# A change to a kernel

A Trainium2 kernel in raw Bass. Each change is traced through the code before it is run; then its result is given, and at the end why.

## The inputs

From the reference program:

~~~python
kernel_name = 'mk_macaron_d1_jaxref_r8_2dbc9f'
~~~

The reference program's inputs, by name, type and shape:

~~~text
L0_attn_q: float32 [2, 512, 512]
L0_attn_w_qkv: float32 [6144, 512]
L0_attn_w_dense: float32 [512, 4096]
L0_ffn_gate_w: float32 [16, 512]
L0_ffn_w_gate_up: float32 [16, 256, 512]
L0_ffn_w_down: float32 [16, 512, 128]
L0_ffn_shared_w_gate_up: float32 [1024, 512]
L0_ffn_shared_w_down: float32 [512, 512]
~~~

## The kernel

This version passes the check below. Parts that the changes do not touch are left out, as marked.

~~~python
from contextlib import ExitStack
from collections import namedtuple
import concourse.bass as bass
from concourse import mybir
F32 = mybir.dt.float32
F32R = mybir.dt.float32r
U32 = mybir.dt.uint32
I32 = mybir.dt.int32
ALU = mybir.AluOpType
ACT = mybir.ActivationFunctionType
AX_X = mybir.AxisListType.X
P = 128
BATCH, SEQ, HID = 2, 512, 512
TOK = BATCH * SEQ
TT = TOK // P
HC = HID // P
NEXP, INTER = 16, 128
NSH = 4
HALF = TT // BATCH
SLOTS = NSH * BATCH
BEFORE = 4
TILES = (2 * TOK + NEXP * (P - 1)) // P
# ... lines 23 to 28 left out
EARLY = (1, 8)
# ... lines 30 to 33 left out
KV, G, D = 8, 4, 128
ST = SEQ // P
SCORE_SCALE = float(D) ** -0.5
MASKED = -1.0e30
EPS = 1e-5
# ... lines 39 to 44 stand in the diff
        def sb(name, shape, dt, stack=keep):
            return stack.enter_context(nc.sbuf_tensor(name, shape, dt))
        def pair(name, shape, stack=keep):
            return [sb(f"{name}_hi", shape, F32R, stack), sb(f"{name}_lo", shape, F32R, stack)]
        def sem(name):
            return keep.enter_context(nc.semaphore(name))
        def sems(prefix, names):
            return namedtuple("Sems", names)(*[sem(f"{prefix}_{n}") for n in names.split()])
        bank = [keep.enter_context(nc.psum_tensor(f"bank{i}", [P, 512], F32)) for i in range(8)]
# ... lines 54 to 56 left out
        gw_raw = sb("gw_raw", [P, HC, NEXP], F32)
        gw = sb("gw", [P, HC, 2, NEXP], F32R)
# ... lines 59 to 73 left out
        rows = sb("rows", [P, TT, 2], U32)
# ... lines 75 to 84 left out
                scores = sb("logits", [P, TT, NEXP], F32, sub)
# ... lines 86 to 92 left out
                chosen = sb("chosen", [P, TT, NEXP], F32R, sub)
# ... lines 94 to 114 left out
        with ExitStack() as st:
            raw_q = sb("raw_q", [P, G, HC, D], F32, st)
            raw_kv = sb("raw_kv", [P, 2, HC, D], F32, st)
# ... lines 118 to 135 stand in the diff
            q_first = sb("q_first", [P, P], F32, st)
            k_first = [sb(f"k_first{b}", [P, P], F32, st) for b in range(2)]
            v_last = [sb(f"v_last{b}", [P, D], F32, st) for b in range(2)]
            pT_last = sb("pT_last", [P, P], F32, st)
# ... lines 140 to 145 stand in the diff
        consts = sems("consts", "mem ident below earlier counts fold ranks zero causal0 causal")
        NORMS = 3
# ... lines 148 to 155 stand in the diff
               for n in range(2)]
        tile_part = sems("tile_part", "front_hi front_lo front_mm back_hi back_lo x_lo")
        gathered = [sem(f"gathered{t}") for t in range(TT)]
# ... lines 159 to 165 stand in the diff
                return
            eng.wait_ge(s, value)
        ones_f = experts[:, (NEXP - 1) * FW + HID:(NEXP - 1) * FW + HID + P]
        below_f = experts[:, (NEXP - 1) * FW + HID + P:(NEXP - 1) * FW + HID + 2 * P]
        block = keep.enter_context(nc.Block())
# ... lines 171 to 191 left out
        def exists(s, first, last):
            return first <= s <= last if isinstance(s, int) else True
        def att_slots(eng, slot):
# ... lines 195 to 199 left out
            for k in range(8 + 1):
                slot(KV - 1, k)
# ... lines 202 to 210 stand in the diff
            return r if isinstance(u, int) and u >= UNITS - G else among[r]
        XPOS = (None, 2, 4, 6)
        def first_cuts(cut, first=0, last=2 + G):
            flat = "p c d -> p (c d)"
            for n, (w, raw) in enumerate([(wks, raw_kv[:, 0]), (wvs, raw_kv[:, 1])]
                                         + [(wqs[r], raw_q[:, r]) for r in range(G)]):
                if first <= n < last:
# ... lines 218 to 228 stand in the diff
                    cut(wvs[0][:].rearrange(flat), wvs[1][:].rearrange(flat), raw_kv[:, 1].rearrange(flat), base + 2)
# ... lines 230 to 236 stand in the diff
            def load_x(pair_at):
                s = (loaded.x0, loaded.x1, loaded.x2, loaded.x3)[pair_at]
                part = slice(2 * pair_at, 2 * pair_at + 2)
                sp.dma_start(x[:, part, :], xv[:, part, :]).then_inc(s, 16)
# ... lines 241 to 254 left out
            def feed_forward(n):
# ... lines 256 to 261 left out
                if n == 0:
                    load_x(2)
                    load_x(3)
# ... lines 265 to 276 stand in the diff
                    if n == 0 and e == 4:
                        load_shared(n, 2)
                    load_expert(e)
                if n == 1:
# ... lines 281 to 287 stand in the diff
                for k in range(4):
                    load_tile(n, 0, k)
                left = range(NEXP // 2 + EARLY[n], NEXP)
# ... lines 291 to 311 left out
                for k in range(TILES % 4):
                    if k == TILES % 4 - 2:
                        sp.wait_ge(moe[n].gu_mm, TILES)
# ... lines 315 to 317 left out
            sp.wait_ge(moe[0].y_mm, TILES)
            sp.dma_start(raw_kv[:], wkv[0]).then_inc(loaded.kv, 16)
# ... lines 320 to 331 stand in the diff
                sp.wait_ge(ffn[1].added, HALF * BEFORE + t + 1)
                sp.dma_start(out[t * P:(t + 1) * P, :], x[:, t, :]).then_inc(stored, 16)
            sp.wait_ge(stored, TT * 16)
        @block.gpsimd
        def _(pool):
# ... lines 337 to 364 left out
            def routed(n):
# ... lines 366 to 379 left out
                at, _ = places(pool, 0)
# ... lines 381 to 383 left out
            def feed_forward(n):
                if n == 1:
# ... lines 386 to 392 stand in the diff
                            out=x_rows, out_offset=bass.IndirectOffsetOnAxis(ap=rows[:, t, m:m + 1], axis=0),
                            in_=xn[:, t, :], in_offset=None).then_inc(route[n].scattered, 16)
# ... lines 395 to 407 left out
            def slot(g, k):
                u = 8 * g + k
                r = k % 4
                if exists(u, 0, UNITS - 1):
                    for i in (3, 2, 0, 1):
                        if i == 3:
                            wait(pool, att.inv, u + 1)
# ... lines 415 to 421 stand in the diff
            feed_forward(0)
# ... lines 423 to 426 left out
            nc.gpsimd.affine_select(out=causal[:, 384:512], in_=causal[:, 384:512], compare_op=ALU.is_ge, fill=MASKED,
                                    base=0, pattern=[[-1, P]], channel_multiplier=1).then_inc(consts.causal, 1)
# ... lines 429 to 431 left out
        def _(act):
            def roots(n, h):
                act.wait_ge(norm[n].var, h + 1)
                part = slice(HALF * h, HALF * h + HALF)
                nc.scalar.activation(root[:, part], rvar[:, part], ACT.Sqrt).then_inc(norm[n].root, 1)
            def turned_norm(n, h):
                for t in range(HALF * h, HALF * h + HALF):
                    act.wait_ge(norm[n].transposed, t + 1)
                    nc.scalar.activation(xnT[0][:, :, t * P:(t + 1) * P],
                                         bank[norm_bank(n, t)][:].rearrange("p (c t) -> p c t", c=HC),
                                         ACT.Copy).then_inc(norm[n].hi, 1)
# ... lines 443 to 526 left out
            def attention():
                def high_parts(g, k):
# ... lines 529 to 531 left out
                        act.wait_ge(att.proj_mm, PROJ_AHEAD + 7 * (2 * g) + XPOS[2] + 1)
# ... lines 533 to 542 stand in the diff
                        wait(act, att.pv_mm, u)
                    if n == 2:
                        nc.scalar.activation(pT_last[:], bank[b][:, hi_col - lo_col:hi_col - lo_col + P], ACT.Copy)
                    nc.scalar.activation(pT[0][:, lo_col:hi_col], bank[b][:, 0:hi_col - lo_col],
                                         ACT.Copy).then_inc(att.t_hi, 1)
# ... lines 548 to 557 left out
                def slot(g, k):
# ... lines 559 to 566 left out
                    if exists(u, 0, UNITS - 1):
                        for n, i in enumerate((3, 2, 0, 1)):
                            act.wait_ge(att.masked, 4 * u + n + 1)
# ... lines 570 to 575 stand in the diff
                        act.wait_ge(att.proj_mm, PROJ_AHEAD + 2)
                        key(1)
                    elif exists(u, 0, UNITS - 2):
                        turns = XPOS[1] if isinstance(u, int) and u == 1 else qpos(u, r)
# ... lines 580 to 589 stand in the diff
                            key(1 - b)
# ... lines 591 to 598 left out
                nc.scalar.activation(vT[:], bank[3][:], ACT.Copy).then_inc(att.v_first, 1)
                act.wait_ge(att.proj_mm, 3)
                query(bank[1])
                roots(1, 1)
                act.wait_ge(att.proj_mm, PROJ_AHEAD + 1)
# ... lines 604 to 620 stand in the diff
                shared(n, 0, 1)
# ... lines 622 to 647 left out
        def _(dve):
            def statistics(n, h):
                s = norm[n]
                part = slice(HALF * h, HALF * h + HALF)
                count = [(2 * HALF + 5) * (n * BATCH + h)]
                def then(ins):
                    count[0] += 1
                    ins.then_inc(norm_chain, 1)
                    dve.wait_ge(norm_chain, count[0])
# ... lines 657 to 663 stand in the diff
                    nc.vector.bn_stats(stats[:, t, :], x[:, t, :]).then_inc(norm_chain, 1)
                    count[0] += 1
                for t in range(HALF * h, HALF * h + HALF):
                    dve.wait_ge(norm_chain, count[0] - HALF + 1 + t % HALF)
                    nc.vector.bn_aggr(mv[:, t, :], stats[:, t, :]).then_inc(norm_chain, 1)
                count[0] += HALF
                dve.wait_ge(norm_chain, count[0])
                then(nc.vector.tensor_scalar(veps[:, part], mv[:, part, 1], EPS, None, ALU.add))
                nc.vector.reciprocal(rvar[:, part], veps[:, part]).then_inc(s.var, 1)
                return then
            def scaled(n, h, then):
                s = norm[n]
                part = slice(HALF * h, HALF * h + HALF)
                dve.wait_ge(s.root, h + 1)
                then(nc.vector.tensor_tensor(newt[:, part], root[:, part], root[:, part], ALU.mult))
                then(nc.vector.tensor_tensor(newt[:, part], newt[:, part], veps[:, part], ALU.mult))
                then(nc.vector.tensor_scalar(newt[:, part], newt[:, part], -0.5, 1.5, ALU.mult, ALU.add))
                then(nc.vector.tensor_tensor(rstd[:, part], newt[:, part], root[:, part], ALU.mult))
                for t in range(HALF * h, HALF * h + HALF):
                    nc.vector.tensor_scalar(xn[:, t, :], x[:, t, :], mv[:, t, 0:1], rstd[:, t:t + 1], ALU.subtract,
                                            ALU.mult).then_inc(s.mul, 1)
            def normalise(n, h):
                scaled(n, h, statistics(n, h))
            def turned_norm(n, h):
                s = norm[n]
                for t in range(HALF * h, HALF * h + HALF):
                    dve.wait_ge(s.hi, t + 1)
                    nc.vector.tensor_tensor(xnT[1][:, :, t * P:(t + 1) * P],
                                            bank[norm_bank(n, t)][:].rearrange("p (c t) -> p c t", c=HC),
                                            xnT[0][:, :, t * P:(t + 1) * P].bitcast(F32),
                                            ALU.subtract).then_inc(s.lo, 1)
# ... lines 695 to 778 left out
            def low(n, s):
                f = ffn[n]
                dve.wait_ge(f.act_hi, s + 1)
                nc.vector.tensor_tensor(ab_of(s)[1][:], sg[s % 2][:], ab_of(s)[0][:].bitcast(F32),
                                        ALU.subtract).then_inc(f.act_lo, 1)
# ... lines 784 to 831 left out
            def combine(n, t):
                for m in range(2):
                    for tile in (t, t + 1):
# ... lines 835 to 838 left out
                        nc.vector.scalar_tensor_tensor(out=x[:, tile, :], in0=yg[:, tile, m, :],
                                                       scalar=wtop[:, tile, m:m + 1], in1=x[:, tile, :],
                                                       op0=ALU.mult, op1=ALU.add).then_inc(moe[n].added, 1)
            def attention():
                def turned_lo(u, n, lo_col, hi_col, b):
                    dve.wait_ge(att.t_hi, 3 * u + n + 1)
                    nc.vector.tensor_tensor(pT[1][:, lo_col:hi_col], bank[b][:, 0:hi_col - lo_col],
# ... lines 846 to 851 stand in the diff
                    if exists(u, 0, UNITS - 1):
                        for n, (i, bk, c) in enumerate(((3, 3, 0), (2, 4, 0), (0, 4, 384), (1, 5, 0))):
# ... lines 854 to 856 left out
                            w = P * (i + 1)
# ... lines 858 to 866 stand in the diff
                    if exists(u, 1, UNITS):
                        turned_lo(u - 1, 2, COL[2], COL[3], 6)
                    if isinstance(u, int) and u == 0:
# ... lines 870 to 872 left out
                        low(kT[1][1][:], bank[0][:], kT[1][0][:], att.proj_out)
                    elif exists(u, 0, UNITS - 2):
# ... lines 875 to 888 stand in the diff
                            low(kT[1 - b][1][:], bank[0][:], kT[1 - b][0][:], att.proj_out)
                        if r == 2:
                            dve.wait_ge(att.proj_mm, PROJ_AHEAD + 7 * quad + XPOS[2] + 1)
# ... lines 892 to 904 left out
                nc.vector.tensor_tensor(vv[0][1][:, 0:3, :].rearrange("p c d -> p (c d)"), bank[0][:, 0:3 * P],
                                        vv[0][0][:, 0:3, :].bitcast(F32).rearrange("p c d -> p (c d)"),
# ... lines 907 to 916 stand in the diff
                    turned_norm(2 * n, 0)
# ... lines 918 to 926 stand in the diff
# ... lines 927 to 960 left out
        def _(pe):
            def turn_norm(n, h):
                if n == 0:
                    pe.wait_ge(consts.ident, 1)
                for t in range(HALF * h, HALF * h + HALF):
                    pe.wait_ge(norm[n].mul, t + 1)
                    if n != 1:
                        wait(pe, norm[n].lo, t - 3)
                    for c in range(HC):
                        last = nc.tensor.transpose(bank[norm_bank(n, t)][:, c * P:(c + 1) * P], xn[:, t, c * P:(c + 1) * P],
                                                   ident[:])
# ... lines 972 to 978 stand in the diff
                    for c in range(HC):
                        nc.tensor.matmul(bank[1 + 2 * b][0:2 * NEXP, :], gw[:, c].rearrange("p a e -> p (a e)"),
# ... lines 981 to 993 left out
            def first_gate_up(n):
                f = ffn[n]
                for m, (a, b) in enumerate(PARTS):
                    if m == 0:
                        pe.wait_ge(f.gu_hi, 1)
                        pe.wait_ge(norm[2 * n].hi, HALF)
                    elif m == 1:
                        pe.wait_ge(norm[2 * n].lo, HALF)
                    else:
# ... lines 1003 to 1009 stand in the diff
                        if m == 2:
                            last.then_inc(done, 1)
# ... lines 1012 to 1111 left out
            def attention():
# ... lines 1113 to 1126 left out
                def turn(par, j, b, at):
                    for i in range(j, ST):
# ... lines 1129 to 1151 stand in the diff
                    before = PROJ_AHEAD + 7 * quad
                    if exists(u, 0, UNITS - 1):
                        if isinstance(u, int) and u == 0:
                            pe.wait_ge(att.v_first, 1)
# ... lines 1156 to 1160 left out
                        for n, (bk, tiles) in enumerate(((3, ((3, 0),)), (4, ((2, 0), (0, 384))), (5, ((1, 0),)))):
# ... lines 1162 to 1164 left out
                            for i, c in tiles:
# ... lines 1166 to 1169 left out
                                for m, (a, z) in enumerate(PARTS):
# ... lines 1171 to 1202 stand in the diff
                            if j == ST - 1:
# ... lines 1204 to 1206 left out
                            for m, (a, z) in enumerate(PARTS):
                                last = nc.tensor.matmul(bank[1][:, j * P:SEQ], vv[bu][a][:, j, :],
                                                        pT[z][:, COL[j]:COL[j] + SEQ - j * P],
                                                        start=(j == 0 and m == 0), stop=False,
                                                        skip_group_check=True)
                        last.then_inc(att.pv_mm, 1)
                    if r and exists(u, 2, UNITS - 5):
# ... lines 1214 to 1220 stand in the diff
                        if r == 3:
                            turn_value(at)
                pe.wait_ge(norm[1].lo, HALF)
                pe.wait_ge(att.w_lo, 1)
# ... lines 1225 to 1227 left out
                pe.wait_ge(att.w_lo, 3)
                project(wqs[0], 0, 0, bank[1])
                pe.wait_ge(att.w_lo, 4)
                project(wqs[1], 0, 0, bank[2])
                pe.wait_ge(att.v_first, 1)
# ... lines 1233 to 1241 stand in the diff
            def feed_forward(n):
# ... lines 1243 to 1288 left out
    return dict(x=q.reshape(TOK, HID), ffn_w=ffn_w, gate_w=gate_w, wq=wq, wkv=wkv, wd=wd)
# ... lines 1290 to 1305 left out
~~~

## The check

Each version is built for the chip and then run in the instruction-level simulator with its race detector on. The run must end, and the outputs must be finite and agree with the reference within bounds. A version can fail by a data race, a semaphore race, a deadlock, NaN or inf, wrong values, a read of memory that it has not written, or a refusal by the build. The simulator fills memory that was never written with NaN and refuses most reads of bytes that still belong to an earlier tile.

## Change 1, to the kernel above

~~~diff
--- before.py
+++ after.py
@@ -39,6 +39,17 @@
 TRI = [P * i * (i + 1) // 2 for i in range(ST + 1)]
 COL = [0, 512, 896, 1152]
 PARTS = ((0, 0), (0, 1), (1, 0))
+PRODUCTS = ("a11", "s2", "s3", "a22", "a12", "s1", "s4")
+WEIGHT = {"a11": "b11", "s2": "t2", "s3": "t3", "a22": "t4", "a12": "b21", "s1": "t1", "s4": "b22"}
+BLOCK = {"a11": (0, 0), "s2": (0, 1), "s3": (1, 1), "a22": (1, 0), "a12": (0, 0), "s1": (1, 1), "s4": (0, 1)}
+FRESH = ("a11", "a12", "s1")
+NP = len(PRODUCTS)
+LEFT = ("a11", "a12", "a22", "s3", "s1", "s2", "s4")
+RIGHT = ("b11", "t3", "t1", "t2", "t4", "b21", "b22")
+SUMS = ("s3", "s1", "s2", "s4")
+DONE = (-8, -7, -5, -3, -1, 0, 2, 4)
+LAST = ("a11", "a12", "s2", "s1", "s3", "s4", "a22")
+LAST_BANK = {"a11": 3, "s2": 3, "s3": 3, "a22": 3, "a12": 0, "s1": 2, "s4": 2}
 def build(nc, x_in, ffn_w, gate_w, wq, wkv, wd, out):
     keep = ExitStack()
     with keep:
@@ -118,18 +129,30 @@
             raw_d = sb("raw_d", [P, G, HID], F32, st)
             with ExitStack() as sub:
                 yg = sb("yg", [P, TT, 2, HID], F32, sub)
-            oT = [[None] * G, [pair(f"oT1_{r}", [P, SEQ], st) for r in range(G)]]
-            pT = pair("pT", [P, TRI[ST]], st)
+            left1 = {i: pair(f"left1_{i}", [P, 2 * P], st) for i in PRODUCTS}
+            first_o = sb("first_o", [P, SEQ], F32, st)
+            pT = pair("pT", [P, COL[ST - 1]], st)
+            o_diff = sb("o_diff", [P, 2 * P], F32, st)
             sp_ = [sb(f"scores{p}", [P, TRI[ST]], F32, st) for p in range(2)]
             wqs = [pair(f"wqs{r}", [P, HC, D], st) for r in range(G)]
             wks = pair("wks", [P, HC, D], st)
             wvs = pair("wvs", [P, HC, D], st)
-            wds = [pair(f"wds{r}", [P, HID], st) for r in range(G)]
+            right = {i: pair(f"right_{i}", [P, 2, HID // 2], st) for i in ("b11", "t2", "t3", "t1")}
             kT = [pair("kT0", [P, SEQ], st), None]
             qT = pair("qT", [P, SEQ], st)
             kT[1] = pair("kT1", [P, SEQ], st)
-            oT[0][G - 1] = pair(f"oT0_{G - 1}", [P, SEQ], st)
-            oT[0][:G - 1] = [pair(f"oT0_{r}", [P, SEQ], st) for r in range(G - 1)]
+            left0 = [{}, {}]
+            def left_block(i, parities):
+                block = pair(f"left0_{i}_{len(parities)}{parities[0]}", [P, 2 * P], st)
+                for b in parities:
+                    left0[b][i] = block
+            for i in ("a22", "s3"):
+                left_block(i, (0, 1))
+            for i in ("a12", "s1", "s4"):
+                left_block(i, (0,))
+            for i in ("a11", "s2"):
+                left_block(i, (0, 1))
+            left_block("a12", (1,))
             vT = sb("vT", [P, SEQ], F32, st)
             vv = [pair(f"vv{b}", [P, ST, D], st) for b in range(2)]
             causal = sb("causal", [P, 512], F32, st)
@@ -140,6 +163,12 @@
             nmax = [sb(f"nmax{p}", [P, ST], F32, st) for p in range(2)]
             psumr = [sb(f"psumr{p}", [P, ST], F32, st) for p in range(2)]
             pinv = [sb(f"pinv{p}", [P, ST], F32, st) for p in range(2)]
+            for i in ("t4", "b21", "b22"):
+                right[i] = pair(f"right_{i}", [P, 2, HID // 2], st)
+            for i in ("s1", "s4"):
+                left_block(i, (1,))
+            raw_b = {f"b{j + 1}{c + 1}": raw_d[:, j::2, c * (HID // 2):(c + 1) * (HID // 2)] for j in range(2) for c in range(2)}
+            raw_b |= dict(t1=raw_b["b11"], t3=raw_b["b12"], t2=raw_b["b11"], t4=raw_b["b11"])
         x_rows = nc.dram_tensor("x_rows", [TILES * P, HID], F32).ap()
         y_rows = nc.dram_tensor("y_rows", [TILES * P, HID], F32).ap()
         loaded = sems("loaded", "x0 x1 x2 x3 gate q kv d")
@@ -148,8 +177,9 @@
         norm = [sems(f"norm{n}", "var root mul transposed hi lo") for n in range(NORMS)]
         norm_chain = sem("norm_chain")
         raw_loaded = [sem(f"raw_loaded{p}") for p in range(2)]
-        route = [sems(f"route{n}", "gate_hi gate_lo logits out turned sub exp chain chosen ranked table rows cleared scattered")
+        route = [sems(f"route{n}", "logits out turned sub exp chain chosen ranked table rows scattered")
                  for n in range(2)]
+        once = sems("once", "gate_hi gate_lo cleared")
         ffn = [sems(f"ffn{n}", "gu_hi gu_lo dn_hi dn_lo g_mm u_mm silu mul act_hi act_lo d_mm added")
                for n in range(2)]
         moe = [sems(f"moe{n}", "weights x_mm x_out gu_mm silu mul h_mm h_out y_mm y_out added")
@@ -159,7 +189,7 @@
         tile_in = [sem(f"tile_in{k}") for k in range(RING)]
         tile_out = [sem(f"tile_out{k}") for k in range(RING)]
         att = sems("att", "w_hi w_lo proj_mm proj_hi proj_out s_mm masked exp inv normed t_mm t_hi t_lo "
-                          "pv_mm pv_hi pv_lo o_mm added v_first")
+                          "pv_mm o_mm added v_first left_hi left_lo left_sum right_hi right_lo right_sum")
         stored = sem("stored")
         def wait(eng, s, value):
             if isinstance(value, int) and value <= 0:
@@ -202,9 +232,38 @@
         def att_tail(slot, first, last):
             for k in range(8 + first, 8 + last + 1):
                 slot(KV - 1, k)
-        def o_bank(u):
-            return bank[(0, 1, 2, 3)[u - UNITS - 1] if isinstance(u, int) and u > UNITS else 2]
         UNITS = KV * BATCH * G
+        def products(g, k):
+            u = 8 * g + k
+            if isinstance(u, int) and u > UNITS:
+                done = NP * (2 * KV - 1)
+                if u == UNITS + 1:
+                    return [(i, done + LAST.index(i), bank[LAST_BANK[i]]) for i in LAST]
+                return []
+            if not exists(u, 5, UNITS):
+                return []
+            first = 2 * ((k - 5) % 4)
+            done = 2 * NP * (g + k // 8) + DONE[k % 8]
+            return [(i, done + n, bank[0 if isinstance(u, int) and u >= UNITS - 1 and i in ("s1", "s4") else 2])
+                    for n, i in enumerate(PRODUCTS[first:first + 2])]
+        def quad_of(g, k):
+            return 2 * g + (k - 5) // 4
+        def left(i, head_pair, b):
+            return left1[i] if head_pair else left0[b][i]
+        def last_read(i, g, k, head_pair):
+            quad = 2 * g + (k - 1) // 4
+            b = (k - 1) // 4 % 2
+            back = 1 if head_pair or left0[0][i] is left0[1][i] else 2
+            return NP * (quad - back) + PRODUCTS.index(i) + 1
+        def evacuated(g, k):
+            quad, r = 2 * g + k // 4, k % 4
+            if r == 0:
+                return att.left_lo, 2 * NP * (quad - 1) + NP + 1
+            if r == 1:
+                return att.left_sum, 2 * len(SUMS) * quad
+            if r == 2:
+                return att.left_lo, 2 * NP * quad + 1
+            return att.left_sum, 2 * len(SUMS) * quad + len(SUMS)
         PROJ_AHEAD = 4
         QPOS = (0, 1, 3, 5)
         def qpos(u, r, among=QPOS):
@@ -218,11 +277,7 @@
                     cut(w[0][:].rearrange(flat), w[1][:].rearrange(flat), raw.rearrange(flat), n + 1)
         def cuts(g, k, cut):
             flat = "p c d -> p (c d)"
-            base = 6 + 10 * g
-            if k == 4:
-                for r in range(G):
-                    n = base + 3 + r if exists(8 * g + k, 0, UNITS - 9) else base + 1 + r
-                    cut(wds[r][0][:], wds[r][1][:], raw_d[:, r], n)
+            base = 6 + 6 * g
             if exists(8 * g + k, 0, UNITS - 9):
                 if k == 3:
                     cut(wks[0][:].rearrange(flat), wks[1][:].rearrange(flat), raw_kv[:, 0].rearrange(flat), base + 1)
@@ -230,7 +285,7 @@
                 if 4 <= k <= 7:
                     r = k - 4
                     cut(wqs[r][0][:].rearrange(flat), wqs[r][1][:].rearrange(flat), raw_q[:, r].rearrange(flat),
-                        base + 7 + r)
+                        base + 3 + r)
         @block.sync
         def _(sp):
             xv = x_in.rearrange("(t p) h -> p t h", p=P)
@@ -265,12 +320,12 @@
                     sp.dma_start(gw_raw[:], gate_w).then_inc(loaded.gate, 16)
                 load_shared(n, 1)
                 if n == 1:
-                    sp.wait_ge(att.o_mm, UNITS)
+                    sp.wait_ge(att.o_mm, 2 * KV * NP)
                 if n == 0:
                     sp.wait_ge(consts.zero, 1)
                     sp.dma_start(x_rows.rearrange("(j p) h -> p j h", p=P),
                                  experts[:, (NEXP - 1) * FW:(NEXP - 1) * FW + HID].unsqueeze(1).to_broadcast([P, TILES, HID])
-                                 ).then_inc(route[n].cleared, 16)
+                                 ).then_inc(once.cleared, 16)
                 def load_expert(e):
                     sp.dma_start(experts[:, e * FW:(e + 1) * FW], ffn_w[e]).then_inc(moe[n].weights, 16)
                 for e in range(NEXP // 2):
@@ -281,7 +336,7 @@
                     load_shared(n, 2)
                 sp.wait_ge(moe[n].weights, LOADED_HALF)
                 if n == 0:
-                    sp.wait_ge(route[n].cleared, 16)
+                    sp.wait_ge(once.cleared, 16)
                 for e in range(NEXP // 2, NEXP // 2 + EARLY[n]):
                     load_expert(e)
                 sp.wait_ge(route[n].scattered, 2 * TT * 16)
@@ -320,12 +375,12 @@
             sp.dma_start(raw_q[:], wq[0]).then_inc(loaded.q, 16)
             sp.dma_start(raw_d[:], wd[0]).then_inc(loaded.d, 16)
             with sp.Fori(1, KV) as g:
-                wait(sp, att.w_hi, 6 + 10 * (g - 1))
-                wait(sp, att.w_lo, 6 + 10 * (g - 1))
+                wait(sp, att.w_hi, 6 + 6 * (g - 1))
+                wait(sp, att.w_lo, 6 + 6 * (g - 1))
                 sp.dma_start(raw_kv[:], wkv[bass.ds(g, 1)].rearrange("a p k c d -> (a p) k c d")).then_inc(loaded.kv, 16)
                 sp.dma_start(raw_q[:], wq[bass.ds(g, 1)].rearrange("a p r c d -> (a p) r c d")).then_inc(loaded.q, 16)
-                wait(sp, att.w_hi, 6 + 10 * (g - 1) + 6)
-                wait(sp, att.w_lo, 6 + 10 * (g - 1) + 6)
+                wait(sp, att.right_hi, NP * g)
+                wait(sp, att.right_lo, NP * g)
                 sp.dma_start(raw_d[:], wd[bass.ds(g, 1)].rearrange("a p r h -> (a p) r h")).then_inc(loaded.d, 16)
             feed_forward(1)
             for t in range(TT):
@@ -386,7 +441,7 @@
                     low_gu(n, 0)
                 pool.wait_ge(route[n].rows, 1)
                 if n == 0:
-                    pool.wait_ge(route[n].cleared, 16)
+                    pool.wait_ge(once.cleared, 16)
                 for t in range(TT):
                     for m in range(2):
                         nc.gpsimd.indirect_dma_start(
@@ -415,7 +470,35 @@
                         s = sp_[k % 2][:, TRI[i]:TRI[i + 1]]
                         nc.gpsimd.tensor_tensor(s, s, pinv[k % 2][:, i:i + 1].to_broadcast([P, P * (i + 1)]),
                                                 ALU.mult).then_inc(att.normed, 1)
+                if 2 <= k <= 6:
+                    rights(g, k)
                 cuts(g, k, low_part)
+            def rights(g, k):
+                def low(i):
+                    n = RIGHT.index(i)
+                    pool.wait_ge(att.right_hi, NP * g + n + 1)
+                    if i in ("t1", "t2", "t3", "t4"):
+                        pool.wait_ge(att.right_sum, 4 * g + ("t1", "t3", "t2", "t4").index(i) + 1)
+                    nc.gpsimd.tensor_tensor(right[i][1][:], raw_b[i], right[i][0][:].bitcast(F32),
+                                            ALU.subtract).then_inc(att.right_lo, 1)
+                def combined(i, a, b):
+                    nc.gpsimd.tensor_tensor(raw_b[i], raw_b[a], raw_b[b], ALU.subtract).then_inc(att.right_sum, 1)
+                if k == 2:
+                    low("b11")
+                    combined("t1", "b12", "b11")
+                    combined("t3", "b22", "b12")
+                if k == 3:
+                    low("t3")
+                if k == 4:
+                    low("t1")
+                    combined("t2", "b22", "t1")
+                    low("t2")
+                if k == 5:
+                    combined("t4", "b21", "t2")
+                    low("t4")
+                if k == 6:
+                    low("b21")
+                    low("b22")
             def low_part(hi, lo, raw, count):
                 wait(pool, att.w_hi, count)
                 nc.gpsimd.tensor_tensor(lo, raw, hi.bitcast(F32), ALU.subtract).then_inc(att.w_lo, 1)
@@ -533,10 +616,37 @@
                     if 4 <= k <= 7 and exists(u, 0, UNITS - 9):
                         act.wait_ge(loaded.q, 16 * (g + 2))
                         act.wait_ge(att.proj_mm, PROJ_AHEAD + 7 * (2 * g + (k - 1) // 4) + QPOS[(k - 1) % 4] + 1)
-                    if k == 4:
+                    for i in {2: ("b11",), 3: ("t3",), 4: ("t1", "t2"), 5: ("t4",), 6: ("b21", "b22")}.get(k, ()):
+                        right_hi(g, i)
+                    cuts(g, k, high_part)
+                def right_hi(g, i):
+                    if i == "b11":
                         act.wait_ge(loaded.d, 16 * (g + 1))
-                        wait(act, att.o_mm, u - 4)
-                    cuts(g, k, high_part)
+                    if i in ("t1", "t2", "t3", "t4"):
+                        act.wait_ge(att.right_sum, 4 * g + ("t1", "t3", "t2", "t4").index(i) + 1)
+                    used = {w: n for n, w in enumerate(WEIGHT[p] for p in PRODUCTS)}[i]
+                    wait(act, att.o_mm, NP * (2 * g - 1) + used + 1)
+                    nc.scalar.activation(right[i][0][:], raw_b[i], ACT.Copy).then_inc(att.right_hi, 1)
+                def left_hi(g, k, i, src):
+                    head_pair, b = ((k - 1) // 2) % 2, (k - 1) // 4 % 2
+                    quad = 2 * g + (k - 1) // 4
+                    if i in SUMS:
+                        act.wait_ge(att.left_sum, len(SUMS) * (2 * quad + head_pair) + SUMS.index(i) + 1)
+                    wait(act, att.o_mm, last_read(i, g, k, head_pair))
+                    nc.scalar.activation(left(i, head_pair, b)[0][:], src, ACT.Copy).then_inc(att.left_hi, 1)
+                def heads(g, k):
+                    u = 8 * g + k
+                    act.wait_ge(att.pv_mm, u)
+                    if k % 2:
+                        wait(act, att.left_lo, NP * (4 * g + k // 2))
+                        nc.scalar.activation(first_o[:], bank[1][:], ACT.Copy)
+                        left_hi(g, k, "a11", bank[1][:, 0:2 * P])
+                    else:
+                        left_hi(g, k, "a12", bank[1][:, 0:2 * P])
+                        left_hi(g, k, "a22", bank[1][:, 2 * P:])
+                        left_hi(g, k, "s3", o_diff[:])
+                        left_hi(g, k, "s1", first_o[:, 2 * P:])
+                        left_hi(g, k, "s2", first_o[:, 0:2 * P])
                 def turned_hi(u, n, lo_col, hi_col, b):
                     act.wait_ge(att.t_mm, 3 * u + n + 1)
                     if n == 0:
@@ -570,6 +680,8 @@
                             s = sp_[par][:, TRI[i]:TRI[i + 1]]
                             nc.scalar.activation(s, s, ACT.Exp, bias=nmax[par][:, i:i + 1], scale=-1.0,
                                                  accum_out=psumr[par][:, i:i + 1]).then_inc(att.exp, 1)
+                    if r in (1, 3) and exists(u, 3, UNITS + 1):
+                        left_hi(g, k - 1, "s4", first_o[:, 0:2 * P])
                     if exists(u, 1, UNITS):
                         turned_hi(u - 1, 2, COL[2], COL[3], 6)
                     if isinstance(u, int) and u == 0:
@@ -580,10 +692,7 @@
                         act.wait_ge(att.proj_mm, PROJ_AHEAD + 7 * quad + turns + 1)
                         query(bank[0])
                     if exists(u, 1, UNITS):
-                        ru, bu = (k - 1) % 4, ((k - 1) // 4) % 2
-                        act.wait_ge(att.pv_mm, u)
-                        wait(act, att.o_mm, u - 1 - ru - 4)
-                        nc.scalar.activation(oT[bu][ru][0][:], bank[1][:], ACT.Copy).then_inc(att.pv_hi, 1)
+                        heads(g, k)
                     if r in (1, 3) and exists(u, 2, UNITS - 5):
                         act.wait_ge(att.proj_mm, PROJ_AHEAD + 7 * quad + XPOS[r] + 1)
                         if r == 1:
@@ -604,17 +713,18 @@
                 value(0)
                 turned_norm(1, 1)
                 att_slots(act, slot)
+                att_tail(slot, 1, 1)
             def feed_forward(n):
                 roots(2 * n, 0)
                 if n == 1:
                     turned_norm(2 * n, 0)
-                    act.wait_ge(att.o_mm, UNITS - HALF)
+                    act.wait_ge(att.o_mm, NP * (2 * KV - 1) + 1)
                 cut_gu(n, 0)
                 if n == 0:
                     turned_norm(2 * n, 0)
                 if n == 0:
                     act.wait_ge(loaded.gate, 16)
-                    nc.scalar.activation(gw[:, :, 0, :], gw_raw[:], ACT.Copy).then_inc(route[n].gate_hi, 1)
+                    nc.scalar.activation(gw[:, :, 0, :], gw_raw[:], ACT.Copy).then_inc(once.gate_hi, 1)
                 roots(2 * n, 1)
                 cut_dn(n, 0)
                 turned_norm(2 * n, 1)
@@ -657,7 +767,7 @@
                 if n == 1:
                     dve.wait_ge(ffn[0].added, HALF * (BEFORE + 1 + h))
                 if n == 2:
-                    dve.wait_ge(att.added, UNITS - HALF * (1 - h))
+                    dve.wait_ge(att.added, NP * (2 * KV - 1 + h))
                 for t in range(HALF * h, HALF * h + HALF):
                     if n == 0 and t % 2 == 0:
                         dve.wait_ge((loaded.x0, loaded.x1, loaded.x2, loaded.x3)[t // 2], 16)
@@ -846,6 +956,40 @@
                                             pT[0][:, lo_col:hi_col].bitcast(F32), ALU.subtract).then_inc(att.t_lo, 1)
                 def low(dst, src, hi, s):
                     nc.vector.tensor_tensor(dst, src, hi.bitcast(F32), ALU.subtract).then_inc(s, 1)
+                def add_product(product, b):
+                    i, before, o_bank = product
+                    half, c = BLOCK[i]
+                    part = x[:, 4 * b + 2 * half:4 * b + 2 * half + 2, c * (HID // 2):(c + 1) * (HID // 2)]
+                    dve.wait_ge(att.o_mm, before + 1)
+                    nc.vector.tensor_tensor(part, o_bank[:].rearrange("p (t c) -> p t c", t=2), part,
+                                            ALU.add).then_inc(att.added, 1)
+                def left_lo(g, k, i, src):
+                    head_pair, b = ((k - 1) // 2) % 2, (k - 1) // 4 % 2
+                    quad = 2 * g + (k - 1) // 4
+                    dve.wait_ge(att.left_hi, NP * (2 * quad + head_pair) + LEFT.index(i) + 1)
+                    if i in SUMS:
+                        dve.wait_ge(att.left_sum, len(SUMS) * (2 * quad + head_pair) + SUMS.index(i) + 1)
+                    block = left(i, head_pair, b)
+                    nc.vector.tensor_tensor(block[1][:], src, block[0][:].bitcast(F32),
+                                            ALU.subtract).then_inc(att.left_lo, 1)
+                def left_sum(dst, a, z, op):
+                    nc.vector.tensor_tensor(dst, a, z, op).then_inc(att.left_sum, 1)
+                def heads(g, k):
+                    u = 8 * g + k
+                    dve.wait_ge(att.pv_mm, u)
+                    if k % 2:
+                        left_lo(g, k, "a11", bank[1][:, 0:2 * P])
+                        return
+                    first, second = first_o[:, 0:2 * P], first_o[:, 2 * P:]
+                    done = len(SUMS) * (4 * g + k // 2 - 1)
+                    dve.wait_ge(att.left_hi, NP * (4 * g + k // 2 - 1) + 1)
+                    left_sum(o_diff[:], first, second, ALU.subtract)
+                    dve.wait_ge(att.left_hi, NP * (4 * g + k // 2 - 1) + LEFT.index("a22") + 1)
+                    left_sum(second, bank[1][:, 2 * P:], second, ALU.add)
+                    left_lo(g, k, "a12", bank[1][:, 0:2 * P])
+                    dve.wait_ge(att.left_sum, done + 2)
+                    left_sum(first, second, first, ALU.subtract)
+                    left_lo(g, k, "a22", bank[1][:, 2 * P:])
                 def slot(g, k):
                     u, par, r, b = 8 * g + k, k % 2, k % 4, (k // 4) % 2
                     quad = 2 * g + k // 4
@@ -858,9 +1002,17 @@
                             nc.vector.tensor_tensor_reduce(sp_[par][:, TRI[i]:TRI[i + 1]], bank[bk][:, c:c + w],
                                                            causal[:, 512 - w:512], -SCORE_SCALE, 3.0e38, ALU.add,
                                                            ALU.min, nmax[par][:, i:i + 1]).then_inc(att.masked, 1)
+                    late = r in (1, 3) and exists(u, 3, UNITS + 1)
+                    if late:
+                        for i, src in (("s3", o_diff[:]), ("s1", first_o[:, 2 * P:]), ("s2", first_o[:, 0:2 * P])):
+                            left_lo(g, k - 1, i, src)
+                        left_sum(first_o[:, 0:2 * P], bank[1][:, 0:2 * P], first_o[:, 0:2 * P], ALU.subtract)
                     if exists(u, 1, UNITS):
                         turned_lo(u - 1, 0, COL[0], COL[1], 6)
                         turned_lo(u - 1, 1, COL[1], COL[2], 7)
+                    todo = products(g, k)
+                    if r and todo and exists(u, 0, UNITS):
+                        add_product(todo.pop(0), b=(k - 5) // 4 % 2)
                     if exists(u, 0, UNITS - 1):
                         dve.wait_ge(att.exp, 4 * u + 4)
                         nc.vector.reciprocal(pinv[par][:], psumr[par][:]).then_inc(att.inv, 1)
@@ -875,14 +1027,12 @@
                         turns = 2 if isinstance(u, int) and u == 1 else qpos(u, r, (0, 1, 3, 4))
                         dve.wait_ge(att.proj_hi, 3 + 6 * quad + turns + 1)
                         low(qT[1][:, P:], bank[0][:, P:], qT[0][:, P:], att.proj_out)
-                    if exists(u, 5, UNITS + 4):
-                        tile = (3, 4, 5, 6, 7, 0, 1, 2)[k % 8]
-                        dve.wait_ge(att.o_mm, u - 4)
-                        nc.vector.tensor_tensor(x[:, tile, :], o_bank(u)[:], x[:, tile, :], ALU.add).then_inc(att.added, 1)
+                    if late:
+                        left_lo(g, k - 1, "s4", first_o[:, 0:2 * P])
+                    for product in todo:
+                        add_product(product, b=(k - 5) // 4 % 2)
                     if exists(u, 1, UNITS):
-                        ru, bu = (k - 1) % 4, ((k - 1) // 4) % 2
-                        dve.wait_ge(att.pv_hi, u)
-                        low(oT[bu][ru][1][:], bank[1][:], oT[bu][ru][0][:], att.pv_lo)
+                        heads(g, k)
                     if exists(u, 2, UNITS - 5):
                         if r == 1:
                             dve.wait_ge(att.proj_hi, 3 + 6 * quad + 2 + 1)
@@ -907,10 +1057,9 @@
                                         ALU.subtract).then_inc(att.proj_out, 2)
                 turned_norm(1, 1)
                 att_slots(dve, slot)
+                att_tail(slot, 1, 1)
                 normalise(2, 0)
-                att_tail(slot, 1, 2)
                 turned_norm(2, 0)
-                att_tail(slot, 3, 4)
             def feed_forward(n):
                 if n == 0:
                     normalise(2 * n, 0)
@@ -918,9 +1067,9 @@
                     low_gu(n, 0)
                 normalise(2 * n, 1)
                 if n == 0:
-                    dve.wait_ge(route[n].gate_hi, 1)
+                    dve.wait_ge(once.gate_hi, 1)
                     nc.vector.tensor_tensor(gw[:, :, 1, :], gw_raw[:], gw[:, :, 0, :].bitcast(F32),
-                                            ALU.subtract).then_inc(route[n].gate_lo, 1)
+                                            ALU.subtract).then_inc(once.gate_lo, 1)
                 turned_norm(2 * n, 1)
                 low_dn(n, 0)
                 shared(n, 0, 1)
@@ -972,7 +1121,7 @@
                     last.then_inc(norm[n].transposed, 1)
             def router(n):
                 if n == 0:
-                    pe.wait_ge(route[n].gate_lo, 1)
+                    pe.wait_ge(once.gate_lo, 1)
                     pe.wait_ge(consts.fold, 2)
                 for b in range(BATCH):
                     pe.wait_ge(norm[2 * n].lo, HALF * (b + 1))
@@ -1003,7 +1152,10 @@
                         pe.wait_ge(f.gu_lo, 1)
                     for half, done in ((0, f.g_mm), (1, f.u_mm)):
                         if n == 1 and m == 0:
-                            pe.wait_ge(att.added, UNITS - 3 + 2 * half)
+                            if half == 0:
+                                pe.wait_ge(att.added, NP * (2 * KV - 1) + LAST.index("a12") + 1)
+                            else:
+                                pe.wait_ge(att.added, NP * (2 * KV - 1) + LAST.index("s4") + 1)
                         for c in range(HC):
                             last = nc.tensor.matmul(bank[2 * half][:], wgu[a][:, c, half, :], xnT[b][:, c, 0:SEQ],
                                                     start=(m == 0 and c == 0), stop=(m == 2 and c == HC - 1))
@@ -1129,23 +1281,28 @@
                         last = nc.tensor.transpose(bank[b][:, at + (i - j) * P:at + (i - j + 1) * P],
                                                    sp_[par][:, TRI[i] + j * P:TRI[i] + (j + 1) * P], ident[:])
                     return last
-                def dense(g, u, k):
-                    if exists(u, 5, UNITS + 4):
-                        r = k % 4
-                        ob = (0, 1, 1, 1, 1, 0, 0, 0)[k % 8]
-                        tile = (r - 1) % 4
-                        wait(pe, att.added, UNITS - HALF if isinstance(u, int) and u > UNITS else u - 5)
+                def dense(product, g, k):
+                    i, before, o_bank = product
+                    quad, b = quad_of(g, k), (k - 5) // 4 % 2
+                    n = RIGHT.index(WEIGHT[i])
+                    pe.wait_ge(att.right_lo, NP * (quad // 2 if isinstance(quad, int) else g - (k < 5)) + n + 1)
+                    pe.wait_ge(att.left_lo, 2 * NP * quad + NP + LEFT.index(i) + 1)
+                    fresh = i in FRESH
+                    if isinstance(before, int) and before > NP * (2 * KV - 1):
+                        chain = [p for p in LAST if LAST_BANK[p] == LAST_BANK[i] and LAST.index(p) < LAST.index(i)]
+                        pe.wait_ge(att.added, NP * (2 * KV - 1) + (LAST.index(chain[-1]) + 1 if chain else 0))
+                    elif not isinstance(before, int) or o_bank is bank[2] or i == "s4":
+                        wait(pe, att.added, before)
+                    for half in range(2):
                         m = 0
-                        for h in range(G):
-                            if k == 5:
-                                pe.wait_ge(att.w_lo, 6 + 10 * g + (3 if exists(u, 0, UNITS - 9) else 1) + h)
-                            if r == 1 and h == G - 1:
-                                pe.wait_ge(att.pv_lo, u - 1)
+                        for head_pair in range(2):
                             for a, z in PARTS:
-                                last = nc.tensor.matmul(o_bank(u)[:], oT[ob][h][a][:, tile * P:(tile + 1) * P],
-                                                        wds[h][z][:], start=(m == 0), stop=(m == 3 * G - 1))
+                                last = nc.tensor.matmul(o_bank[:, half * 2 * P:(half + 1) * 2 * P],
+                                                        left(i, head_pair, b)[a][:, half * P:(half + 1) * P],
+                                                        right[WEIGHT[i]][z][:, head_pair], start=(fresh and m == 0),
+                                                        stop=(m == 5), skip_group_check=True)
                                 m += 1
-                        last.then_inc(att.o_mm, 1)
+                    last.then_inc(att.o_mm, 1)
                 def slot(g, k):
                     u, par, r, b = 8 * g + k, k % 2, k % 4, (k // 4) % 2
                     quad = 2 * g + k // 4
@@ -1171,32 +1328,46 @@
                                     last = nc.tensor.matmul(bank[bk][:, c:c + P * (i + 1)], qT[a][:, i * P:(i + 1) * P],
                                                             kT[b][z][:, 0:P * (i + 1)], start=(m == 0), stop=(m == 2))
                             last.then_inc(att.s_mm, 1)
+                    todo = products(g, k)
+                    if isinstance(u, int) and u == UNITS:
+                        dense(todo.pop(), g, k)
                     if exists(u, 1, UNITS):
                         pe.wait_ge(att.normed, 4 * u)
                         wait(pe, att.t_lo, 3 * (u - 1))
                         turn(1 - par, 0, 6, 0).then_inc(att.t_mm, 1)
                         turn(1 - par, 1, 7, 0).then_inc(att.t_mm, 1)
+                    if isinstance(u, int) and u == UNITS:
+                        dense(products(g, k + 1)[0], g, k + 1)
+                    if r and todo and exists(u, 0, UNITS):
+                        dense(todo.pop(0), g, k)
                     if isinstance(u, int) and u == 0:
                         pe.wait_ge(norm[1].lo, TT)
                         project(wks, 1, PROJ_AHEAD)
                     elif exists(u, 0, UNITS - 2):
                         if k == 7:
-                            pe.wait_ge(att.w_lo, 6 + 10 * g + 7)
+                            pe.wait_ge(att.w_lo, 6 + 6 * g + 3)
                         elif k < 3:
-                            wait(pe, att.w_lo, 6 + 10 * (g - 1) + 8 + k)
+                            wait(pe, att.w_lo, 6 + 6 * (g - 1) + 4 + k)
                         turns = XPOS[1] if isinstance(u, int) and u == 1 else qpos(u, r)
                         project(wqs[(k + 1) % 4], ((k + 1) // 4) % 2, before + turns)
-                    if isinstance(u, int) and u >= UNITS - 1:
-                        dense(g, u, k)
+                    if isinstance(u, int) and u == UNITS - 1:
+                        dense(todo.pop(0), g, k)
+                    if isinstance(u, int) and u > UNITS:
+                        for product in todo[1:]:
+                            if product[0] == "s1":
+                                turn_norm(2, 0)
+                            dense(product, g, k)
+                        todo = []
                     if exists(u, 1, UNITS):
                         pe.wait_ge(att.t_lo, 3 * (u - 1) + 1)
                         turn(1 - par, 2, 6, 0)
                         turn(1 - par, 3, 6, 256).then_inc(att.t_mm, 1)
-                    if not isinstance(u, int) or u < UNITS - 1:
-                        dense(g, u, k)
+                    for product in todo:
+                        dense(product, g, k)
                     if exists(u, 1, UNITS):
                         bu = ((k - 1) // 4) % 2
-                        wait(pe, att.pv_lo, u - 1)
+                        if exists(u, 2, UNITS):
+                            pe.wait_ge(*evacuated(g, k))
                         for j in range(ST):
                             if j != 3:
                                 pe.wait_ge(att.t_lo, 3 * (u - 1) + j + 1)
@@ -1214,7 +1385,7 @@
                         at = before + XPOS[r]
                         if r == 1:
                             if k == 5:
-                                pe.wait_ge(att.w_lo, 6 + 10 * g + 2)
+                                pe.wait_ge(att.w_lo, 6 + 6 * g + 2)
                             project(wks, 1 - b, at)
                         if r == 2:
                             project(wvs, 1 - b, at)
@@ -1233,9 +1404,7 @@
                 turn_value(1)
                 turn_norm(1, 1)
                 att_slots(pe, slot)
-                att_tail(slot, 1, 2)
-                turn_norm(2, 0)
-                att_tail(slot, 3, 4)
+                att_tail(slot, 1, 1)
             def keep_busy(count):
                 for _ in range(count):
                     nc.tensor.transpose(bank[0][:, 0:P], ident[:], ident[:])
~~~

### Trace

1. The hunks in order.
   - Constants: seven `PRODUCTS`, with `WEIGHT`, `BLOCK`, `FRESH`, `LEFT`, `RIGHT`, `SUMS`, `DONE`, `LAST`.
   - SBUF: `oT` and `wds` go; `left1`, `left0`, `first_o`, `o_diff`, `right` arrive; `pT` shrinks; `raw_b` views `raw_d`.
   - Semaphores: `once` takes three route names; `pv_hi`/`pv_lo` go; `left_*` and `right_*` arrive.
   - Helpers: `products`, `last_read`, `evacuated`; `cuts` drops from 10 to 6 per group.
   - SP: new thresholds on `w_*`, `right_*`, `o_mm`.
   - Pool: `rights`. ACT: `right_hi`, `left_hi`, `heads`. DVE: `add_product`, `left_lo`, `left_sum`, `heads`.
   - PE: new `dense` on banks 2, 0, 3, with a changed order and tail.

2. Algebra. Is this a correct seven-product scheme? `first_o` holds the even head, so its halves are A11 and A21; bank 1 of the odd head gives A12 and A22. `o_diff` = A11−A21 (s3), `second` = A22+A21 (s1), `first` = s1−A11 (s2), then A12−s2 (s4). On the right, t1=b12−b11, t3=b22−b12, t2=b22−t1, t4=b21−t2. The intended running sums are P(a11) for block (0,0), +P(s2) for (0,1), +P(s3) for (1,1), +P(a22) for (1,0). Then a fresh P(a12) goes to (0,0), a fresh P(s1) to (1,1), and +P(s4) to (0,1). With the negated t4 these are the correct block sums, provided PSUM really keeps each running sum.

3. Counts. For k=5..8 of group 0, `first` is 0, 2, 4, 6. `done` is 14·0+`DONE[5]`=0, then 2, 4, and for k=8 it is 14·1−8=6. For k=9 it is 14−7=7. These are consecutive product numbers, so `o_mm` and `added` agree. The final quad starts at 7·15=105 and ends at 112 = `2 * KV * NP`, the SP wait.

4. Bank 1 reuse. Does PE overwrite head outputs still being read? At r=2 the wait is `left_lo` 14·quad+1, the low a11, which follows both ACT reads through `left_hi`. At r=3 it is `left_sum` 8·quad+4, the s4 sum, the last DVE reader of the odd head. r=0 uses the second pair's a11, and r=1 the second pair's s4 sum at 8·quad. The ACT and DVE reads of bank 1 are separated by `LEFT.index("a22") + 1`. No collision opens here.

5. `first_o` and `o_diff`. Can ACT rewrite `first_o` early? It first waits `left_lo` ≥ 7·(4g+k//2), so all seven low parts of the former pair are done. DVE's in-place s2 result is read by ACT before the s4 sum replaces it, because `left_lo("s2")` waits on its `left_hi`. That s4 sum then raises `left_sum` before ACT's s4 cut. Both directions are ordered.

6. Right operands. ACT cuts in the order b11, t3, t1, t2, t4, b21, b22, equal to `RIGHT`. Pool overwrites b11 with t1 only after `low("b11")`, which waits on `right_hi`. t2 and t4 follow the low parts of t1 and t2, which also waited for those sums. Group reuse waits `NP * (2 * g - 1) + used + 1`, the product that last used the buffer. The `raw_d` reload waits seven cuts of each kind per group. GpSimd operands here are all in SBUF, so they are legal.

7. Left reuse and hangs. For group 0, slot 5, shared `left0` a11 of quad 1 must wait for quad 0's a11 product. PE does that product early in slot 5, before the `pv_mm` that `heads` needs, so no cycle results. s2 of quad 0 needs `left_lo` 7+6=13; DVE produces it in its `late` block of slot 5, without waiting on that product. At r=2 `left0` s2 is reused after that product. The per-parity a12, s1, s4 go back two quads. A first trip and a steady trip both advance.

8. PSUM accumulation. Both halves of a product lie in one bank: `o_bank[:, half * 2 * P:(half + 1) * 2 * P]` is columns 0–255, then 256–511, and 512 fp32 are one 2 KiB bank. Inside `for half in range(2):` stands `m = 0`, and the flag is `start=(fresh and m == 0)`. So a fresh product issues a start twice, once per half. Does the second start disturb the first half? The Trainium skill's PSUM page says that `first_mm` clears the written bits of the whole 2 KiB bank on the quadrants it writes, leaving the data.

9. Quad 0 by hand. Product a11, half 0: start, then five accumulating matmuls; columns 0–255 hold P(a11) and their bits are set. Half 1: start clears all 512 columns' bits, then sets only 256–511. P(a11) itself is intact, and DVE adds it correctly to block (0,0).
   Product s2 is not in `FRESH`. Its half 0 matmul at m=0 finds columns 0–255 with bits clear, so it overwrites P(a11); m=1..5 accumulate. Half 1 finds its bits set and adds. So columns 0–255 hold P(s2) alone and columns 256–511 hold P(a11)+P(s2).

10. Does anything restore the bits? Between the two products, `pe.wait_ge(att.added, before)` only lets DVE read the bank, and VectorE or ScalarE accesses do not change the bits. The PE work between them in the printed slot targets other banks. `skip_group_check=True` turns off a group check and does not alter the flags.

11. Consequence. `add_product` takes `p (t c) -> p t c` with t=2, so half 0 is the first token tile of the block. Block (0,1) lacks P(a11) there; s3 and a22 then build on the short sum, so (1,1) and (1,0) lack it too. In the second chain, s1 starts both halves and s4 is not fresh, so half 0 of (0,1) also loses P(s1). The last quad repeats this in banks 3 and 2. It happens for every quad, with all values finite.

12. Remaining places. The `once` names are renamed consistently in the printed places. The tail's `dense` skips the `added` wait only for bank 0's a12 and s1; s4 keeps it. In the last quad a12 in bank 0 waits 105, which covers the bank 0 reads of s1 and s4. The norm wait 105 + 7·h matches the final adds. The space total cannot be formed, because many allocations are left out.

13. Weighing. The ordering checks close, so no earlier race or hang stands out. The start issued for half 1 clears half 0's bits on every schedule, and the next accumulating product overwrites a whole term in three of four output blocks. No NaN arises, since overwritten data is valid. The forecast is finite but wrong outputs.

Verdict before the run: it gives wrong values (chance of passing: 22 in 100).

### Result

The version failed with a data race.

~~~text
RaceCondition: Single-core race (core 0)
READ(x) without proper synchronization with prior op WRITE(x) which is DVE instruction #1849, but this READ is only synchronized with DVE instructions through #1847.
Prior Instruction I-7488 : DVE TensorTensor wait:S[att_o_mm]>=106 out=[dt.float32@x_set+2048:[[4096, 128], [512, 2], [1, 256]]] in=[dt.float32@bank3_set:[[512, 128], [1, 512]], dt.float32@x_set+2048:[[4096, 128], [512, 2], [1, 256]]] op=AluOpType.add  update:S[att_added]++1
Current Instruction I-7490 : DVE TensorTensor wait:S[att_o_mm]>=107 out=[dt.float32@x_set+2048:[[4096, 128], [512, 2], [1, 256]]] in=[dt.float32@bank0_set:[[512, 128], [1, 512]], dt.float32@x_set+2048:[[4096, 128], [512, 2], [1, 256]]] op=AluOpType.add  update:S[att_added]++1
~~~

## Trying a fix

The prior write of `x` waits `att_o_mm` 106, product a11 of the last quad; the current read waits 107, a12. `LAST` puts them together and `BLOCK` gives both (0,0). PE's a12 waits only `added` 105, so DVE lacks a wait on its own write. s1 then s3 on (1,1) repeats this: s3 waits 108, not 109. Waiting in `add_product` covers both.

Behind it, PE calls `turn_norm(2, 0)` before s1, needing `norm[2].mul`, while DVE runs `normalise(2, 0)` only after adding s1: a deadlock. Normalising before slot 65 would instead strand ACT's roots behind `left_sum`; just before s1's add suits both.

Steps 8 to 11 hold too: half 1's start clears half 0's bits, so only half 0 may start.

~~~diff
--- before.py
+++ after.py
@@ -962,4 +962,6 @@
                     part = x[:, 4 * b + 2 * half:4 * b + 2 * half + 2, c * (HID // 2):(c + 1) * (HID // 2)]
                     dve.wait_ge(att.o_mm, before + 1)
+                    if isinstance(before, int) and before >= NP * (2 * KV - 1):
+                        dve.wait_ge(att.added, before)
                     nc.vector.tensor_tensor(part, o_bank[:].rearrange("p (t c) -> p t c", t=2), part,
                                             ALU.add).then_inc(att.added, 1)
@@ -1031,4 +1033,6 @@
                         left_lo(g, k - 1, "s4", first_o[:, 0:2 * P])
                     for product in todo:
+                        if isinstance(u, int) and u > UNITS and product[0] == "s1":
+                            normalise(2, 0)
                         add_product(product, b=(k - 5) // 4 % 2)
                     if exists(u, 1, UNITS):
@@ -1059,5 +1063,4 @@
                 att_slots(dve, slot)
                 att_tail(slot, 1, 1)
-                normalise(2, 0)
                 turned_norm(2, 0)
             def feed_forward(n):
@@ -1300,5 +1303,6 @@
                                 last = nc.tensor.matmul(o_bank[:, half * 2 * P:(half + 1) * 2 * P],
                                                         left(i, head_pair, b)[a][:, half * P:(half + 1) * P],
-                                                        right[WEIGHT[i]][z][:, head_pair], start=(fresh and m == 0),
+                                                        right[WEIGHT[i]][z][:, head_pair],
+                                                        start=(fresh and half == 0 and m == 0),
                                                         stop=(m == 5), skip_group_check=True)
                                 m += 1
~~~

Each last-quad add now waits for all earlier adds, and `before` equals their number, so no shared block races. DVE normalises batch 0, which needs only `added` 105, before it asks for s1, so PE can go on. Half 1 finds its bits cleared by half 0's start and overwrites. The risks are the left-out `norm_bank`, the buffers the second feed-forward reuses, and a second reading of the written bits. No SBUF is added. Chance of passing: 66 in 100.

The patched version passed the check.

The pass confirms that the race is gone and that the tail runs through with finite, correct outputs; the patched version was not run on a chip. The waits cure the two shared blocks that lacked one, (0,0) and (1,1), and also order adds to different blocks, such as s2 after a12, which is more than needed. The seven products and PE's interleaved `turn_norm(2, 0)` stay. The moved `normalise` and the single start were not run alone.

## Why change 1 failed

The deciding rule is the message's: DVE queue order does not order a read after a write. The Trainium skill's VectorE page agrees that the DRAIN does not make it safe. Before the change, consecutive adds went to different entries of `tile = (3, 4, 5, 6, 7, 0, 1, 2)[k % 8]`. Whether a chip would return stale data is unclear: the measured cases are scalar and tile-tail reads.

The trace in hindsight. No step traced the tail's DVE adds against each other. Of the tail, step 12 checked only PE's bank waits and the norm threshold, and step 13 concluded "The ordering checks close". Listing `BLOCK` beside `LAST` would have shown the shared blocks. Following `turn_norm(2, 0)` to the DVE line that feeds it would have shown a wait that cannot end, where step 13 saw no hang.

Step 12 also misdescribes the tail. a11 has `before` 105, not above 105, and in bank 3 it takes no `added` wait; a12 does wait, for 105. Its clause that only a12 and s1 skip the wait contradicts its own later sentence.

Steps 8 to 11 name a further fault that follows from the skill's PSUM page. The failing run stopped at the race, before any comparison of outputs, so the predicted wrong values were never seen. The patched version starts once per fresh product and passes, but no run kept the second start with the race mended.

To carry over. When accumulating adds are reordered or their sources are spread over several PSUM banks, list the destination of each add on the engine, and check that its wait implies the completion of the last add to the same bytes, not merely that its own source is ready. Then check that work interleaved on one engine is fed before the other engine blocks on what follows it.
